# A change to a kernel

A Trainium2 kernel in Tile. Each change is traced through the code before it is run; then its result is given, and at the end why.

## The inputs

From the reference program:

~~~python
kernel_name = 'mk_xattn_ffn_d1_seqx_r4_c0eb26'
~~~

The reference program's inputs, by name, type and shape:

~~~text
x: float32 [8, 112, 512]
ctx_1024: float32 [8, 375, 256]
L0_xattn_Wq: float32 [512, 2048]
L0_xattn_Wk: float32 [256, 2048]
L0_xattn_Wv: float32 [256, 2048]
L0_xattn_Wo: float32 [2048, 512]
L0_xattn_gq: float32 [128]
L0_xattn_gk: float32 [128]
L0_ffn_W1: float32 [2048, 512]
L0_ffn_B1: float32 [2048]
L0_ffn_W2: float32 [512, 2048]
L0_ffn_B2: float32 [512]
~~~

## The kernel

This version passes the check below.

~~~python
import math
from contextlib import ExitStack
import concourse.bass as bass
import concourse.tile as tile
from concourse import mybir
from concourse.masks import make_identity
from concourse._compat import with_exitstack
F32 = mybir.dt.float32
BF16 = mybir.dt.bfloat16
I32 = mybir.dt.int32
AF = mybir.ActivationFunctionType
ALU = mybir.AluOpType
AX = mybir.AxisListType
PSUM = bass.MemoryType.PSUM
EPS = 1e-5
Q = 127.0
MAGIC = 12582912.0
RSQRT_SEED = float(0x5F3759DF)
ENG = mybir.EngineType
ORDERED = (ENG.PE, ENG.DVE, ENG.Activation, ENG.SP)
LOG_EXP = "natural_log_exp_and_others"
@with_exitstack
def xattn_ffn_kernel(
    ctx: ExitStack,
    tc: tile.TileContext,
    x: bass.AP,
    cT: bass.AP,
    wq: bass.AP,
    wk: bass.AP,
    wv: bass.AP,
    wo: bass.AP,
    gq: bass.AP,
    gk: bass.AP,
    w1T: bass.AP,
    b1: bass.AP,
    w2T: bass.AP,
    b2: bass.AP,
    out: bass.AP,
):
    nc = tc.nc
    P = 128
    B, S, C = x.shape
    CC, SK = cT.shape[1:]
    INNER = wq.shape[1]
    D = gq.shape[0]
    F = w1T.shape[1]
    KC, KCC, KF = C // P, CC // P, F // P
    HG = 4
    NG = INNER // (HG * D)
    GW = HG * D
    NJ = 3
    SKP = NJ * P
    ROWS = [min(P, SK - j * P) for j in range(NJ)]
    BK = 32
    NB = P // BK
    HB = BK // 2
    NF = S // HB
    BP = 2
    NPAIR = B // BP
    TP = BP * S
    NW = 512
    PIECE = 2048
    NP = KC * F // PIECE
    block = nc.cur_bb.bb
    first = len(block.instructions)
    def in_written_order():
        last = {}
        edge = mybir.DependencyInfo(mybir.DependencyClass.NoSync, mybir.DependencyReason.DATA)
        for ins in list(block.instructions)[first:]:
            if ins.engine in ORDERED:
                if ins.engine in last:
                    tc.add_manual_dep(ins, last[ins.engine], edge, reason="order")
                last[ins.engine] = ins.name
    const = ctx.enter_context(tc.tile_pool(name="const", bufs=1))
    small = ctx.enter_context(tc.tile_pool(name="small", bufs=3))
    wpool = ctx.enter_context(tc.tile_pool(name="wpool", bufs=1))
    work = ctx.enter_context(tc.tile_pool(name="work", bufs=2))
    ffn = ctx.enter_context(tc.tile_pool(name="ffn", bufs=1))
    dram = ctx.enter_context(tc.tile_pool(name="dram", bufs=2, space=bass.MemoryType.DRAM))
    ps_mm = ctx.enter_context(tc.tile_pool(name="ps_mm", bufs=3, space=PSUM))
    ps_tr = ctx.enter_context(tc.tile_pool(name="ps_tr", bufs=1, space=PSUM))
    ps_sc = ctx.enter_context(tc.tile_pool(name="ps_sc", bufs=4, space=PSUM))
    def mm_tile(name):
        return ps_mm.tile([P, NW], F32, tag="mm", name=name)
    def tr_tile(name):
        return ps_tr.tile([P, NW], F32, tag="tr", name=name)
    def trh_tile(name, i):
        pool, tag = ((ps_tr, "tr"), (ps_mm, "mm"))[i % 2]
        return pool.tile([P, 2 * NW], BF16, tag=tag, name=name)
    nc.scalar.preload_act_table_set(LOG_EXP)
    ident = const.tile([P, P], F32, name="ident")
    make_identity(nc, ident)
    ident_h = const.tile([P, P], BF16, name="ident_h")
    nc.vector.tensor_copy(ident_h, ident)
    ones = const.tile([P, 1], F32, name="ones")
    nc.vector.memset(ones, 1.0)
    eps = const.tile([P, 1], F32, name="eps")
    nc.vector.memset(eps, EPS)
    eps_d = const.tile([P, 1], F32, name="eps_d")
    nc.vector.memset(eps_d, D * EPS)
    gq_sb = const.tile([D, 1], F32, name="gq_sb")
    gk_sb = const.tile([D, 1], F32, name="gk_sb")
    gqk = const.tile([D, 1], F32, name="gqk")
    w1q = const.tile([P, KC, F], BF16, name="w1q")
    w2q = const.tile([P, KF, C], BF16, name="w2q")
    absw1 = const.tile([P, 1], F32, name="absw1")
    absw2 = const.tile([P, 1], F32, name="absw2")
    b1_sb = const.tile([S, F], F32, name="b1_sb")
    b2_sb = const.tile([S, C], F32, name="b2_sb")
    def rsqrt(y, ss, rows, n, scale, eps_t):
        a = small.tile([P, 16], F32, tag="rs_a", name="rs_a")[:rows, :n]
        g = small.tile([P, 16], F32, tag="rs_g", name="rs_g")[:rows, :n]
        t = small.tile([P, 16], F32, tag="rs_t", name="rs_t")[:rows, :n]
        u = small.tile([P, 16], F32, tag="rs_u", name="rs_u")[:rows, :n]
        nc.scalar.activation(t, ss, AF.Ln, bias=eps_t[:rows], scale=scale)
        nc.vector.tensor_scalar(a, ss, scale, eps_t[:rows], ALU.mult, ALU.add)
        nc.scalar.activation(g, t, AF.Exp, scale=-0.5)
        nc.vector.tensor_tensor(u, g, g, ALU.mult)
        nc.vector.scalar_tensor_tensor(u, u, -0.5, a, ALU.mult, ALU.mult)
        nc.vector.scalar_tensor_tensor(y, u, 1.5, g, ALU.add, ALU.mult)
    def layernorm_stats(src, mv):
        st = small.tile([S, 6], F32, tag="bn", name="bn")
        nc.vector.bn_stats(out=st, in_=src)
        nc.vector.bn_aggr(out=mv, in_=st)
    def quant_scale(absmax, rows):
        s = small.tile([P, 1], F32, tag="qs", name="qs")[:rows]
        nc.vector.reciprocal(s, absmax)
        nc.vector.tensor_scalar(s, s, Q, None, ALU.mult)
        return s
    p_bufs = []
    for n in range(HG):
        p_bufs.append(const.tile([P, SKP], F32, name=f"probs_{n}"))
        nc.vector.memset(p_bufs[n], 0.0)
    def load_wq(g):
        wq_t = wpool.tile([P, KC, GW], F32, tag="wq", name=f"wq_{g}")
        nc.sync.dma_start(
            out=wq_t, in_=wq[:, bass.ts(g % NG, GW)].rearrange("(k p) n -> p k n", p=P)
        )
        return wq_t
    def load_wk(g):
        wk_t = wpool.tile([P, KCC, GW], F32, tag="wk", name=f"wk_{g}", bufs=2)
        nc.sync.dma_start(
            out=wk_t, in_=wk[:, bass.ts(g % NG, GW)].rearrange("(k p) n -> p k n", p=P)
        )
        return wk_t
    def load_wvo(g):
        cols = bass.ts(g % NG, GW)
        wv_t = wpool.tile([P, KCC, GW], F32, tag="wv", name=f"wv_{g}")
        wo_t = wpool.tile([P, HG, C], F32, tag="wo", name=f"wo_{g}")
        nc.sync.dma_start(out=wv_t, in_=wv[:, cols].rearrange("(k p) n -> p k n", p=P))
        nc.sync.dma_start(out=wo_t, in_=wo[cols, :].rearrange("(h p) c -> p h c", p=P))
        return wv_t, wo_t
    def load_ctx(b):
        t = work.tile([P, KCC, SKP], F32, tag="cT", name=f"cT_{b}", bufs=3)
        nc.vector.memset(t[:, :, SK:], 0.0)
        nc.sync.dma_start(out=t[:, :, :SK], in_=cT[b].rearrange("(k p) s -> p k s", p=P))
        return t
    def load_x(p, tag):
        t = work.tile([S, BP, C], F32, tag=tag, name=f"{tag}_{p}", bufs=1)
        nc.sync.dma_start(out=t, in_=x[p * BP : (p + 1) * BP].rearrange("b s c -> s b c"))
        return t
    def weight_piece(srcT, width, i, tag):
        st = ffn.tile([P, PIECE], F32, tag="hid", name=f"stage_{tag}_{i}")
        n_k = PIECE // width
        nc.sync.dma_start(
            out=st.rearrange("p (k n) -> p k n", n=width),
            in_=srcT[i * n_k * P : (i + 1) * n_k * P, :].rearrange("(k p) n -> p k n", p=P),
        )
        return st
    def weight_absmax(srcT, width, i, pm, absmax, tag):
        st = weight_piece(srcT, width, i, f"{tag}_max")
        yield
        nc.vector.tensor_reduce(pm[:, i : i + 1], st, AX.X, ALU.max, apply_absolute_value=True)
        if i == NP - 1:
            pm1 = small.tile([P, 1], F32, tag="pm1", name=f"pm1_{tag}")
            nc.vector.tensor_reduce(pm1, pm, AX.X, ALU.max)
            nc.gpsimd.partition_all_reduce(absmax, pm1, P, bass.bass_isa.ReduceOp.max)
    def weight_quantize(srcT, width, i, absmax, dst, tag):
        st = weight_piece(srcT, width, i, f"{tag}_q")
        yield
        nc.vector.tensor_scalar(st, st, quant_scale(absmax, P), MAGIC, ALU.mult, ALU.add)
        nc.vector.tensor_scalar(dst[:, bass.ts(i, PIECE)], st, MAGIC, Q, ALU.subtract, ALU.min)
    weight_jobs = []
    for srcT, width, absmax, dst, tag in (
        (w1T, F, absw1, w1q.rearrange("p k n -> p (k n)"), "w1"),
        (w2T, C, absw2, w2q.rearrange("p k n -> p (k n)"), "w2"),
    ):
        pm = const.tile([P, NP], F32, name=f"pm_{tag}")
        for i in range(NP):
            weight_jobs.append(lambda a=(srcT, width, i, pm, absmax, tag): weight_absmax(*a))
        for i in range(NP):
            weight_jobs.append(lambda a=(srcT, width, i, absmax, dst, tag): weight_quantize(*a))
    def normed_tokens(p, x_t):
        mv = small.tile([S, BP, 2], F32, tag="mv", name=f"mv_{p}")
        for i in range(BP):
            layernorm_stats(x_t[:, i, :], mv[:, i, :])
            yield
        rstd = small.tile([S, BP], F32, tag="rstd", name=f"rstd_{p}")
        rsqrt(rstd, mv[:, :, 1], S, BP, 1.0, eps)
        yield
        xns = []
        for i in range(BP):
            xn = x_t[:, i, :]
            nc.vector.tensor_scalar(xn, xn, mv[:, i, 0:1], rstd[:, i : i + 1], ALU.subtract, ALU.mult)
            xns.append(xn)
        yield xns
    def channels_first(p, i, xn, xnT):
        pt = tr_tile(f"pxn_{p}_{i}")
        for k in range(KC):
            nc.tensor.transpose(pt[:, k * S : (k + 1) * S], xn[:, k * P : (k + 1) * P], ident[:S, :S])
        nc.scalar.copy(
            xnT[:, :, i * S : (i + 1) * S], pt[:, : KC * S].rearrange("p (k s) -> p k s", s=S)
        )
    def context_rows(b, cT_t):
        c_t = work.tile([P, NJ, CC], F32, tag="c", name=f"c_{b}", bufs=3)
        for j0, j1 in ((0, 2), (2, 3)):
            pt = tr_tile(f"pc_{b}_{j0}")
            for j in range(j0, j1):
                for k in range(KCC):
                    nc.tensor.transpose(
                        pt[:, (j - j0) * CC + k * P : (j - j0) * CC + (k + 1) * P],
                        cT_t[:, k, j * P : (j + 1) * P], ident,
                    )
            nc.scalar.copy(
                c_t[:, j0:j1, :].rearrange("p j c -> p (j c)"), pt[:, : (j1 - j0) * CC]
            )
            yield c_t
    queried = {}
    def queries(G, wq_t, xnT, h0):
        if h0 == 0:
            queried[G] = [work.tile([D, HG, TP], F32, tag="qT", name=f"qT_{G}"), None, []]
        pq = mm_tile(f"pq_{G}_{h0}")
        for h in range(h0, h0 + 2):
            for k in range(KC):
                nc.tensor.matmul(
                    pq[:, (h - h0) * TP : (h - h0 + 1) * TP], wq_t[:, k, h * D : (h + 1) * D],
                    xnT[:, k, :], start=(k == 0), stop=(k == KC - 1),
                )
        sq = work.tile([D, 2, TP], F32, tag="qsq", name=f"qsq_{G}_{h0}")
        nc.scalar.activation(sq.rearrange("p h t -> p (h t)"), pq[:, : 2 * TP], AF.Square)
        queried[G][2].append(sq)
        yield
        nc.vector.tensor_scalar(
            queried[G][0][:, h0 : h0 + 2, :].rearrange("p h t -> p (h t)"), pq[:, : 2 * TP],
            gqk, None, ALU.mult,
        )
    def query_sums(G):
        pss = ps_sc.tile([P, NW], F32, tag="sc", name=f"pss_{G}")
        for h in range(HG):
            for i in range(BP):
                col = i * HG + h
                nc.tensor.matmul(
                    pss[:S, col : col + 1], queried[G][2][h // 2][:, h % 2, i * S : (i + 1) * S], ones,
                    start=True, stop=True,
                )
        yield
        rq = work.tile([S, BP * HG], F32, tag="rq", name=f"rq_{G}")
        rsqrt(rq, pss[:S, : BP * HG], S, BP * HG, 1.0, eps_d)
        queried[G][1] = rq
    def keys(u, cT_t, wk_t):
        kk = work.tile([P, NJ, GW], F32, tag="kk", name=f"kk_{u}")
        ss = small.tile([P, NJ, HG], F32, tag="kss", name=f"kss_{u}")
        for j in range(NJ):
            pk = mm_tile(f"pkk_{u}_{j}")
            for k in range(KCC):
                nc.tensor.matmul(
                    pk[:, :GW], cT_t[:, k, j * P : (j + 1) * P], wk_t[:, k, :],
                    start=(k == 0), stop=(k == KCC - 1),
                )
            nc.scalar.copy(kk[:, j, :], pk[:, :GW])
            sq = work.tile([P, GW], F32, tag="ksq", name=f"ksq_{u}_{j}")
            nc.scalar.activation(sq, pk[:, :GW], AF.Square)
            nc.vector.tensor_reduce(ss[:, j, :], sq.rearrange("p (h d) -> p h d", d=D), AX.X, ALU.add)
            yield
        rk = small.tile([P, NJ, HG], F32, tag="rk", name=f"rk_{u}")
        rsqrt(rk.rearrange("p j h -> p (j h)"), ss.rearrange("p j h -> p (j h)"), P, NJ * HG, 1.0 / D, eps)
        yield
        kz = work.tile([P, NB, NJ, HG, BK], F32, tag="kz", name=f"kz_{u}", bufs=1)
        for j in range(NJ):
            kv = kk[:, j, :].rearrange("p (h d) -> p h d", d=D)
            nc.vector.tensor_tensor(kv, kv, rk[:, j, :].unsqueeze(2).to_broadcast([P, HG, D]), ALU.mult)
            nc.vector.transpose(
                kz[:, :, j, :, :].rearrange("p a h r -> p h a r"),
                kk[:, j, :].rearrange("p (h a r) -> p h a r", h=HG, r=BK),
            )
            if j == NJ - 1:
                kd = dram.tile([NB, BK, NB, NJ * HG * BK], F32, tag="kd", name=f"kd_{u}")
                for i in range(NB):
                    nc.sync.dma_start(
                        out=kd[:, :, i, :].rearrange("a d n -> d a n"),
                        in_=kz[i * BK : (i + 1) * BK, :, :, :, :].rearrange("d a j h r -> d a (j h r)"),
                    )
                kds[u] = kd
            yield
    def fetch_keys(u, kd):
        kT = work.tile([D, NB, NJ, HG, BK], F32, tag="kT", name=f"kT_{u}")
        nc.sync.dma_start(
            out=kT.rearrange("p i j h r -> p (i j h r)"), in_=kd.rearrange("a d i n -> (a d) (i n)")
        )
        return kT
    def attention_probs(u, qT, rq, kT):
        i = u % BP
        sc, total = [], small.tile([S, HG], F32, tag="total", name=f"total_{u}")
        for h in range(HG):
            sc.append(ps_sc.tile([P, NW], F32, tag="sc", name=f"sc_{u}_{h}"))
            nc.tensor.matmul(
                sc[h][:S, : SKP].rearrange("p (j i r) -> p j i r", j=NJ, r=BK), qT[:, h, i * S : (i + 1) * S],
                kT[:, :, :, h, :].rearrange("p i j r -> p j i r"), start=True, stop=True,
            )
        for h0 in range(0, HG, 2):
            scale = rq[:, i * HG + h0 : i * HG + h0 + 2]
            top = small.tile([S, 2], F32, tag="top", name=f"top_{u}_{h0}")
            for h in range(2):
                nc.vector.tensor_reduce(top[:, h : h + 1], sc[h0 + h][:S, :SK], AX.X, ALU.max, negate=True)
            bias = small.tile([S, 2], F32, tag="bias", name=f"bias_{u}_{h0}")
            nc.vector.tensor_tensor(bias, top, scale, ALU.mult)
            for h in range(2):
                nc.scalar.activation(
                    p_bufs[h0 + h][:S, :SK], sc[h0 + h][:S, :SK], AF.Exp, bias=bias[:, h : h + 1],
                    scale=scale[:, h : h + 1], accum_out=total[:, h0 + h : h0 + h + 1],
                )
        yield
        inv = small.tile([S, HG], F32, tag="inv", name=f"inv_{u}")
        nc.vector.reciprocal(inv, total)
        yield
        for h in range(HG):
            nc.scalar.mul(p_bufs[h][:S, :SK], p_bufs[h][:S, :SK], inv[:, h : h + 1])
    def send_probs(u):
        pz = work.tile([P, NB, 2, NJ, HG, HB], F32, tag="pz", name=f"pz_{u}", bufs=1)
        for h in range(HG):
            nc.vector.transpose(
                pz[:, :, :, :, h, :].rearrange("p a f j q -> p j a f q"),
                p_bufs[h].rearrange("p (j a r) -> p j a r", j=NJ, r=BK),
            )
        pd = dram.tile([NB, BK, NF, NJ * HG * HB], F32, tag="pd", name=f"pd_{u}")
        for i in range(NB):
            n = min(2, NF - 2 * i)
            nc.sync.dma_start(
                out=pd[:, :, 2 * i : 2 * i + n, :].rearrange("a r f n -> r a (f n)"),
                in_=pz[i * BK : (i + 1) * BK, :, :n, :, :, :].rearrange("r a f j h q -> r a (f j h q)"),
            )
        return pd
    def probs_tile(u):
        return work.tile([P, NF, NJ, HG, HB], F32, tag="pT", name=f"pT_{u}")
    def fetch_probs(u, pd):
        pT = probs_tile(u)
        nc.sync.dma_start(
            out=pT.rearrange("p f j h q -> p (f j h q)"), in_=pd.rearrange("a r f n -> (a r) (f n)")
        )
        return pT
    def probs_T(u):
        pT = probs_tile(u)
        for h in range(HG):
            pp = mm_tile(f"pp_{u}_{h}")
            for j in range(NJ):
                nc.tensor.transpose(
                    pp[:, j * S : (j + 1) * S], p_bufs[h][:S, j * P : (j + 1) * P], ident[:S, :S]
                )
            dst = pT[:, :, :, h, :].rearrange("p f j q -> p j f q")
            src = pp[:, : NJ * S].rearrange("p (j f q) -> p j f q", j=NJ, q=HB)
            if h % 2:
                nc.vector.tensor_copy(dst, src)
            else:
                nc.scalar.copy(dst, src)
        return pT
    weighed = {}
    def weigh_context(u, c_t, pT, k):
        G, i = divmod(u, BP)
        if (i, k) == (0, 0):
            weighed[G] = work.tile([P, KCC, HG, BP, S], F32, tag="wc", name=f"wc_{G}", bufs=1)
        pu = mm_tile(f"pu_{u}_{k}")
        for j in range(NJ):
            nc.tensor.matmul(
                pu[:, : HG * S], c_t[: ROWS[j], j, k * P : (k + 1) * P],
                pT[: ROWS[j], :, j, :, :].rearrange("p f h q -> p f (h q)"),
                start=(j == 0), stop=(j == NJ - 1),
            )
        yield
        nc.scalar.copy(
            weighed[G][:, k, :, i, :].rearrange("p h (f q) -> p f h q", q=HB),
            pu[:, : HG * S].rearrange("p (f h q) -> p f h q", h=HG, q=HB),
        )
    oTs, aTs = {}, {}
    def values(G, wv_t, h0, i=None):
        if G not in oTs:
            oTs[G] = work.tile([D, HG, TP], F32, tag="oT", name=f"oT_{G}", bufs=1)
        wc = weighed[G]
        lo, n = (0, TP) if i is None else (i * S, S)
        step = NW // n
        po = mm_tile(f"po_{G}_{h0}_{lo}")
        for h in range(h0, h0 + step):
            for k in range(KCC):
                nc.tensor.matmul(
                    po[:, (h - h0) * n : (h - h0 + 1) * n], wv_t[:, k, h * D : (h + 1) * D],
                    wc[:, k, h, :, :].rearrange("p b s -> p (b s)")[:, lo : lo + n],
                    start=(k == 0), stop=(k == KCC - 1),
                )
        nc.scalar.copy(
            oTs[G][:, h0 : h0 + step, lo : lo + n],
            po[:, : step * n].rearrange("p (h t) -> p h t", t=n),
        )
    def project_out(G, wo_t, c0, i=None):
        p, g = divmod(G, NG)
        if p not in aTs:
            aTs[p] = work.tile([P, KC, TP], F32, tag="aT", name=f"aT_{p}", bufs=1)
        lo, n = (0, TP) if i is None else (i * S, S)
        step = NW // n
        pw = mm_tile(f"pw_{G}_{c0}_{lo}")
        for c in range(c0, c0 + step):
            for h in range(HG):
                nc.tensor.matmul(
                    pw[:, (c - c0) * n : (c - c0 + 1) * n], wo_t[:, h, c * P : (c + 1) * P],
                    oTs[G][:, h, lo : lo + n], start=(h == 0), stop=(h == HG - 1),
                )
        yield
        dst = aTs[p][:, c0 : c0 + step, lo : lo + n]
        src = pw[:, : step * n].rearrange("p (c t) -> p c t", t=n)
        if g == 0:
            nc.vector.tensor_copy(dst, src)
        else:
            nc.vector.tensor_tensor(dst, dst, src, ALU.add)
    def row_absmax(src, name):
        m = small.tile([S, 1], F32, tag="rowmax", name=name)
        nc.vector.tensor_reduce(m, src, AX.X, ALU.max, apply_absolute_value=True)
        return m
    def dequant_scale(m, absw, name):
        d = small.tile([S, 1], F32, tag="deq", name=name, bufs=4)
        nc.vector.tensor_scalar(d, m, absw[:S], 1.0 / (Q * Q), ALU.mult, ALU.mult)
        return d
    def quantize_rows(dst, t, absmax):
        nc.vector.tensor_scalar(t, t, quant_scale(absmax, S), MAGIC, ALU.mult, ALU.add)
        nc.vector.tensor_scalar(dst, t, MAGIC, Q, ALU.subtract, ALU.min)
    def transpose_rows(dst, src, k0, n, name, i=0):
        pt = trh_tile(f"{name}_{k0}", i)
        for k in range(k0, k0 + n):
            nc.tensor.transpose(
                pt[:, (k - k0) * S : (k - k0 + 1) * S], src[:, k * P : (k + 1) * P], ident_h[:S, :S]
            )
        nc.vector.tensor_copy(dst[:, k0 : k0 + n, :].rearrange("p k s -> p (k s)"), pt[:, : n * S])
    def residual(p, i, x2):
        pa = tr_tile(f"pa_{p}_{i}")
        for c in range(KC):
            nc.tensor.transpose(pa[:S, c * P : (c + 1) * P], aTs[p][:, c, i * S : (i + 1) * S], ident)
        nc.vector.tensor_tensor(x2[:, i, :], x2[:, i, :], pa[:S, :C], ALU.add)
    class FeedForward:
        def __init__(self, p, i, x2):
            self.p, self.i, self.x2 = p, i, x2[:, i, :]
            self.all_x2 = x2
            self.n = f"{p}_{i}"
        def add(self):
            residual(self.p, self.i, self.all_x2)
        def stats(self, mv, rstd):
            self.mv, self.rstd = mv, rstd
        def quantize_in(self):
            n = self.n
            xn = ffn.tile([S, C], F32, tag="y", name=f"xn2_{n}")
            nc.vector.tensor_scalar(xn, self.x2, self.mv[:, 0:1], self.rstd, ALU.subtract, ALU.mult)
            m = row_absmax(xn, f"m1_{n}")
            self.d1 = dequant_scale(m, absw1, f"d1_{n}")
            self.xq = ffn.tile([S, C], BF16, tag="xq", name=f"xq_{n}")
            quantize_rows(self.xq, xn, m)
        def turn_in(self, i=0):
            self.xqT = ffn.tile([P, KC, S], BF16, tag="xqT", name=f"xqT_{self.n}")
            transpose_rows(self.xqT, self.xq, 0, KC, f"pxq_{self.n}", i)
        def bias_out(self):
            nc.vector.tensor_tensor(self.x2, self.x2, b2_sb, ALU.add)
        def hidden(self, n):
            if n == 0:
                self.hid = ffn.tile([P, PIECE], F32, tag="hid", name=f"hid_{self.n}")[:S, :]
            cols = bass.ts(n, NW)
            ph = mm_tile(f"ph_{self.n}_{n}")
            for k in range(KC):
                nc.tensor.matmul(
                    ph[:S, :], self.xqT[:, k, :], w1q[:, k, cols], start=(k == 0), stop=(k == KC - 1)
                )
            yield
            nc.vector.scalar_tensor_tensor(
                self.hid[:, cols], ph[:S, :], self.d1, b1_sb[:, cols], ALU.mult, ALU.add
            )
        def gelu(self):
            nc.scalar.activation(self.hid, self.hid, AF.Gelu_apprx_tanh)
            nc.scalar.preload_act_table_set(LOG_EXP)
        def largest(self):
            self.m = row_absmax(self.hid, f"m2_{self.n}")
            self.d2 = dequant_scale(self.m, absw2, f"d2_{self.n}")
        def quantize_hidden(self):
            self.hq = ffn.tile([S, F], BF16, tag="hq", name=f"hq_{self.n}")
            quantize_rows(self.hq, self.hid, self.m)
            self.hqT = ffn.tile([P, KF, S], BF16, tag="hqT", name=f"hqT_{self.n}")
        def turn_hidden(self, half, i=0):
            transpose_rows(self.hqT, self.hq, half * KF // 2, KF // 2, f"phq_{self.n}", i)
        def output(self):
            py = mm_tile(f"py_{self.n}")
            for k in range(KF):
                nc.tensor.matmul(
                    py[:S, :C], self.hqT[:, k, :], w2q[:, k, :], start=(k == 0), stop=(k == KF - 1)
                )
            yield
            y = ffn.tile([S, C], F32, tag="y", name=f"y_{self.n}")
            nc.vector.scalar_tensor_tensor(y, py[:S, :C], self.d2, self.x2, ALU.mult, ALU.add)
            nc.sync.dma_start(out=out[self.p * BP + self.i], in_=y)
    def pair_stats(p, x2):
        mv = small.tile([S, BP, 2], F32, tag="mv2", name=f"mv2_{p}", bufs=2)
        rstd = small.tile([S, BP], F32, tag="rstd2", name=f"rstd2_{p}", bufs=2)
        for i in range(BP):
            layernorm_stats(x2[:, i, :], mv[:, i, :])
        rsqrt(rstd, mv[:, :, 1], S, BP, 1.0, eps)
        return [(mv[:, i, :], rstd[:, i : i + 1]) for i in range(BP)]
    NGG = NPAIR * NG
    NU = NGG * BP
    cTs, cs, kds, kTs, pTs, pds = {}, {}, {}, {}, {}, {}
    wqs, wks, wvos, xs, xnTs = {}, {}, {}, {}, {}
    def batch_of(u):
        return u // (NG * BP) * BP + u % BP
    def run(gen):
        for _ in gen:
            pass
    def make_keys(u):
        return keys(u, cTs[batch_of(u)], wks[u // BP]) if u < NU else iter(())
    jobs = iter(weight_jobs)
    staged = []
    def weight_job():
        if staged:
            run(staged.pop())
        job = next(jobs, None)
        if job is not None:
            staged.append(job())
            next(staged[0])
    wks[0] = load_wk(0)
    cTs[0] = load_ctx(0)
    xs[0] = load_x(0, "x1")
    cTs[1] = load_ctx(1)
    wqs[0] = load_wq(0)
    nc.sync.dma_start(out=gq_sb, in_=gq.rearrange("(d o) -> d o", o=1))
    nc.sync.dma_start(out=gk_sb, in_=gk.rearrange("(d o) -> d o", o=1))
    wks[1] = load_wk(1)
    xnTs[0] = work.tile([P, KC, TP], F32, tag="xnT", name="xnT_0")
    tok = normed_tokens(0, xs[0])
    k0, k1, k2 = make_keys(0), make_keys(1), make_keys(2)
    next(k0)
    next(k0)
    next(tok)
    next(k0)
    next(tok)
    next(k0)
    next(tok)
    xns = next(tok)
    next(k1)
    next(k0)
    next(k1)
    channels_first(0, 0, xns[0], xnTs[0])
    next(k0)
    next(k1)
    channels_first(0, 1, xns[1], xnTs[0])
    next(k0)
    next(k1)
    nc.vector.tensor_tensor(gqk, gq_sb, gk_sb, ALU.mult)
    next(k2)
    q0 = queries(0, wqs[0], xnTs[0], 0)
    q1 = queries(0, wqs[0], xnTs[0], 2)
    next(q0)
    next(k1)
    run(q0)
    next(k2)
    next(k1)
    next(k2)
    next(q1)
    kTs[0] = fetch_keys(0, kds.pop(0))
    next(k1)
    next(k2)
    run(q1)
    wqs[1] = load_wq(1)
    c0, c1 = context_rows(0, cTs[0]), context_rows(1, cTs[1])
    cs[0] = next(c0)
    ssum = query_sums(0)
    next(ssum)
    next(k2)
    run(ssum)
    run(c0)
    next(k2)
    cs[1] = next(c1)
    next(k2)
    kTs[1] = fetch_keys(1, kds.pop(1))
    run(c1)
    ff, x2 = [], None
    for u in range(NU):
        G, i = divmod(u, BP)
        p, g = divmod(G, NG)
        at = (g, i)
        end = u == NU - 1
        fed = bool(ff)
        at_probs = attention_probs(u, *queried[G][:2], kTs.pop(u))
        next(at_probs)
        if u > 0 and u + 1 < NU:
            kTs[u + 1] = fetch_keys(u + 1, kds.pop(u + 1))
        if u > 0:
            pTs[u - 1] = fetch_probs(u - 1, pds.pop(u - 1))
        pu = []
        if u > 1:
            pu = [weigh_context(u - 2, cs[batch_of(u - 2)], pTs[u - 2], k) for k in range(KCC)]
            next(pu[0])
        if fed:
            if at == (1, 1):
                ff[0].quantize_in()
            elif at == (2, 1):
                ff[0].quantize_hidden()
            elif at == (3, 0):
                ff[1].quantize_in()
            elif at == (3, 1):
                ff[1].largest()
                if p == NPAIR - 1:
                    ff[1].quantize_hidden()
        if p + 1 < NPAIR and at == (2, 0):
            tok = normed_tokens(p + 1, xs[p + 1])
            next(tok)
            next(tok)
            next(tok)
        next(at_probs)
        for w in pu[:1]:
            run(w)
        if p + 1 < NPAIR and at == (2, 1):
            xnTs[p + 1] = work.tile([P, KC, TP], F32, tag="xnT", name=f"xnT_{p + 1}")
            channels_first(p + 1, 0, xns[0], xnTs[p + 1])
        if at == (0, 1) and p > 0:
            crows = context_rows(p * BP + 1, cTs[p * BP + 1])
            next(crows)
        if at == (3, 1) and p + 1 < NPAIR:
            crows = context_rows(p * BP + 2, cTs[p * BP + 2])
            next(crows)
        for w in pu[1:]:
            next(w)
        run(at_probs)
        for w in pu[1:]:
            run(w)
        pTs.pop(u - 2, None)
        if not end:
            pds[u] = send_probs(u)
        if fed and at == (1, 1):
            ff[0].bias_out()
        if fed and at == (3, 0):
            ff[1].bias_out()
        if 2 <= u <= 10:
            weight_job()
        if u == 9:
            nc.sync.dma_start(out=b1_sb, in_=b1.partition_broadcast(S))
            nc.sync.dma_start(out=b2_sb, in_=b2.partition_broadcast(S))
        if i == 0 and G > 0:
            wvos[G - 1] = load_wvo(G - 1)
        if i == 0 and G + 2 < NGG:
            wks[G + 2] = load_wk(G + 2)
        if i == 1 and G + 2 < NGG:
            wqs[G + 2] = load_wq(G + 2)
        if p + 1 < NPAIR:
            if at == (1, 0):
                xs[p + 1] = load_x(p + 1, "x1")
                cTs[(p + 1) * BP] = load_ctx((p + 1) * BP)
            if at == (2, 0):
                cTs[(p + 1) * BP + 1] = load_ctx((p + 1) * BP + 1)
        kg = make_keys(u + 2) if u > 0 else iter(())
        turn = None
        if fed and at == (2, 1):
            turn = ff[0]
        if fed and at == (0, 0):
            turn = ff[1]
        next(kg, None)
        if p + 1 < NPAIR and at == (2, 1):
            channels_first(p + 1, 1, xns[1], xnTs[p + 1])
        if (at == (0, 1) and p > 0) or (at == (3, 1) and p + 1 < NPAIR):
            cs[p * BP + 1 + (g > 0)] = next(crows)
            run(crows)
        next(kg, None)
        if turn:
            turn.turn_hidden(0)
        next(kg, None)
        if turn:
            turn.turn_hidden(1)
        if fed and at == (1, 1):
            ff[0].turn_in()
        if fed and at == (3, 0):
            ff[1].turn_in()
        next(kg, None)
        def hidden_two(f, n):
            h = [f.hidden(m) for m in (n, n + 1)]
            next(h[0])
            next(h[1])
            return h
        if i == 0:
            q = [queries(G + 1, wqs[G + 1], xnTs[(G + 1) // NG], h0) for h0 in (0, 2)] if G + 1 < NGG else []
            hs = []
            for a in q[:1]:
                next(a)
            next(kg, None)
            for a in q[:1]:
                run(a)
            if fed and at == (1, 0):
                ff[0].add()
            if fed and at == (3, 0):
                hs = hidden_two(ff[1], 0)
            if fed and at == (0, 0):
                o = ff[1].output()
                next(o)
            next(kg, None)
            for h in hs:
                run(h)
            for a in q[1:]:
                next(a)
            next(kg, None)
            for a in q[1:]:
                run(a)
            if fed and at == (0, 0):
                run(o)
                ff = []
            if fed and at == (1, 0):
                ff[1].add()
                for f, s in zip(ff, pair_stats(p - 1, x2)):
                    f.stats(*s)
            if fed and at == (3, 0):
                hs = hidden_two(ff[1], 2)
                for h in hs:
                    run(h)
                ff[1].gelu()
        else:
            v = wvos.get(G - 1)
            hs = []
            if v:
                values(G - 1, v[0], 0)
            next(kg, None)
            if fed and at == (1, 1):
                hs = hidden_two(ff[0], 0)
            for h in hs:
                run(h)
            next(kg, None)
            if v:
                values(G - 1, v[0], 2)
            if fed and at == (1, 1):
                hs = hidden_two(ff[0], 2)
            if fed and at == (2, 1):
                o = ff[0].output()
                next(o)
            ss_next = query_sums(G + 1) if G + 1 < NGG else iter(())
            next(ss_next, None)
            if fed and end:
                ff[1].turn_hidden(0)
                ff[1].turn_hidden(1)
            for h in hs:
                run(h)
            run(ss_next)
            next(kg, None)
            if fed and at == (1, 1):
                ff[0].gelu()
            pw = [project_out(G - 1, v[1], c0) for c0 in (0, 2)] if v else []
            for w in pw[:1]:
                next(w)
            if fed and at == (2, 1):
                run(o)
            for w in pw[:1]:
                run(w)
            for w in pw[1:]:
                run(w)
            if fed and end:
                run(ff[1].output())
            wvos.pop(G - 1, None)
            if v and g == 0:
                x2 = load_x(p - 1, "x2")
                ff = [FeedForward(p - 1, n, x2) for n in range(BP)]
        if fed:
            if at == (2, 0):
                ff[0].largest()
            if at == (3, 1) and not end:
                ff[1].quantize_hidden()
        if p + 1 < NPAIR and at == (2, 0):
            xns = next(tok)
        if 2 <= u <= 10:
            weight_job()
    last = NGG - 1
    p = NPAIR - 1
    wv_t, wo_t = load_wvo(last)
    x2 = load_x(p, "x2")
    ff = [FeedForward(p, i, x2) for i in range(BP)]
    stats = []
    for i in range(BP):
        stats.append((
            small.tile([S, 2], F32, tag="mv3", name=f"mv3_{i}", bufs=2),
            small.tile([S, 1], F32, tag="rstd3", name=f"rstd3_{i}", bufs=2),
        ))
        ff[i].stats(*stats[i])
    def norm(i):
        ff[i].add()
        layernorm_stats(ff[i].x2, stats[i][0])
        rsqrt(stats[i][1], stats[i][0][:, 1:2], S, 1, 1.0, eps)
    for k in range(KCC):
        run(weigh_context(NU - 2, cs[batch_of(NU - 2)], pTs[NU - 2], k))
    pTs[NU - 1] = probs_T(NU - 1)
    values(last, wv_t, 0, 0)
    run(weigh_context(NU - 1, cs[batch_of(NU - 1)], pTs[NU - 1], 0))
    run(project_out(last, wo_t, 0, 0))
    run(weigh_context(NU - 1, cs[batch_of(NU - 1)], pTs[NU - 1], 1))
    norm(0)
    ff[0].quantize_in()
    values(last, wv_t, 0, 1)
    run(project_out(last, wo_t, 0, 1))
    ff[0].turn_in()
    m4s = [small.tile([S, F // NW], F32, tag="m4", name=f"m4_{i}", bufs=2) for i in range(BP)]
    def activate(f, n, m4):
        cols = bass.ts(n, NW)
        run(f.hidden(n))
        nc.scalar.activation(f.hid[:, cols], f.hid[:, cols], AF.Gelu_apprx_tanh)
    def piece_max(f, n, m4):
        nc.vector.tensor_reduce(
            m4[:, n : n + 1], f.hid[:, bass.ts(n, NW)], AX.X, ALU.max, apply_absolute_value=True
        )
    def end_scale(f, m4):
        f.m = small.tile([S, 1], F32, tag="rowmax", name=f"m2_{f.n}")
        nc.vector.tensor_reduce(f.m, m4, AX.X, ALU.max)
        f.qs = quant_scale(f.m, S)
        f.d2 = dequant_scale(f.m, absw2, f"d2_{f.n}")
        f.hq = ffn.tile([S, F], BF16, tag="hq", name=f"hq_{f.n}")
        f.hqT = ffn.tile([P, KF, S], BF16, tag="hqT", name=f"hqT_{f.n}")
    def end_piece(f, n):
        cols = bass.ts(n, NW)
        nc.vector.tensor_scalar(f.hid[:, cols], f.hid[:, cols], f.qs, MAGIC, ALU.mult, ALU.add)
        nc.vector.tensor_scalar(f.hq[:, cols], f.hid[:, cols], MAGIC, Q, ALU.subtract, ALU.min)
        pt = trh_tile(f"phq_{f.n}_{n}", n)
        for k in range(NW // P):
            nc.tensor.transpose(
                pt[:, k * S : (k + 1) * S], f.hq[:, n * NW + k * P : n * NW + (k + 1) * P], ident_h[:S, :S]
            )
        nc.scalar.copy(
            f.hqT[:, n * (NW // P) : (n + 1) * (NW // P), :].rearrange("p k s -> p (k s)"),
            pt[:, : NW // P * S],
        )
    norm(1)
    activate(ff[0], 0, m4s[0])
    ff[1].quantize_in()
    activate(ff[0], 1, m4s[0])
    ff[1].turn_in()
    activate(ff[0], 2, m4s[0])
    piece_max(ff[0], 0, m4s[0])
    activate(ff[0], 3, m4s[0])
    for n in range(1, F // NW):
        piece_max(ff[0], n, m4s[0])
    end_scale(ff[0], m4s[0])
    for n in range(F // NW):
        end_piece(ff[0], n)
    ff[0].bias_out()
    o = ff[0].output()
    activate(ff[1], 0, m4s[1])
    activate(ff[1], 1, m4s[1])
    next(o)
    piece_max(ff[1], 0, m4s[1])
    activate(ff[1], 2, m4s[1])
    piece_max(ff[1], 1, m4s[1])
    activate(ff[1], 3, m4s[1])
    run(o)
    for n in range(2, F // NW):
        piece_max(ff[1], n, m4s[1])
    end_scale(ff[1], m4s[1])
    for n in range(F // NW):
        end_piece(ff[1], n)
    ff[1].bias_out()
    run(ff[1].output())
    in_written_order()
def kernel(**inputs):
    import numpy as np
    import concourse.bacc as bacc
    from concourse.bass_utils import run_bass_kernel_spmd
    given = {
        "x": inputs["x"],
        "ctxT": np.asarray(inputs["ctx_1024"]).transpose(0, 2, 1),
        "wq": inputs["L0_xattn_Wq"],
        "wk": inputs["L0_xattn_Wk"],
        "wv": inputs["L0_xattn_Wv"],
        "wo": inputs["L0_xattn_Wo"],
        "gq": inputs["L0_xattn_gq"],
        "gk": inputs["L0_xattn_gk"],
        "w1T": np.asarray(inputs["L0_ffn_W1"]).T,
        "b1": inputs["L0_ffn_B1"],
        "w2T": np.asarray(inputs["L0_ffn_W2"]).T,
        "b2": inputs["L0_ffn_B2"],
    }
    nc = bacc.Bacc("TRN2", target_bir_lowering=False, num_devices=1)
    arrays, args = {}, []
    for name, a in given.items():
        a = np.ascontiguousarray(a)
        arrays[f"in_{name}"] = a
        args.append(nc.dram_tensor(f"in_{name}", a.shape, mybir.dt.from_np(a.dtype), kind="ExternalInput").ap())
    shape = np.shape(inputs["x"])
    args.append(nc.dram_tensor("out_0", shape, F32, kind="ExternalOutput").ap())
    with tile.TileContext(nc) as tc:
        xattn_ffn_kernel(tc, *args)
    r = run_bass_kernel_spmd(nc, [arrays], core_ids=[0])
    return r.results[0]["out_0"]
~~~

## The check

Each version is built for the chip and then run in the instruction-level simulator with its race detector on. The run must end, and the outputs must be finite and agree with the reference within bounds. A version can fail by a data race, a semaphore race, a deadlock, NaN or inf, wrong values, a read of memory that it has not written, or a refusal by the build. The simulator fills memory that was never written with NaN and refuses most reads of bytes that still belong to an earlier tile. Tile gives a tile its slot at its first write; tiles of one tag take their slots in the order in which the code first writes them, while other ready work may be reordered; a deadlock over slots is found when the kernel is built. The race detector takes semaphore waits and drains, with what follows from them, as order. Queue order serves between TensorE's matmuls and transposes, except in the row-tile case below; on another engine it does not order a compute instruction's write after an earlier compute instruction's read, whatever the distance. It also counts as data races, when nothing orders them, two engines on one PSUM bank and 32-partition quadrant, reads included; two matmuls from different row tiles of one tiling mode into one bank and quadrant; and two Pool instructions in which different Q7 cores both read or both write the same 16 partitions, the cores being counted from each operand's start partition. A wait on an engine's compute instruction covers its earlier compute instructions. Most reads of SBUF or PSUM bytes last written under another tensor's name are refused, padding included.

## Change 1, to the kernel above

~~~diff
--- before.py
+++ after.py
@@ -639,7 +639,7 @@
             ff[0].bias_out()
         if fed and at == (3, 0):
             ff[1].bias_out()
-        if 2 <= u <= 10:
+        if 4 <= u <= 10:
             weight_job()
         if u == 9:
             nc.sync.dma_start(out=b1_sb, in_=b1.partition_broadcast(S))
@@ -669,11 +669,9 @@
             cs[p * BP + 1 + (g > 0)] = next(crows)
             run(crows)
         next(kg, None)
+        next(kg, None)
         if turn:
             turn.turn_hidden(0)
-        next(kg, None)
-        if turn:
-            turn.turn_hidden(1)
         if fed and at == (1, 1):
             ff[0].turn_in()
         if fed and at == (3, 0):
@@ -692,18 +690,20 @@
             next(kg, None)
             for a in q[:1]:
                 run(a)
+            if turn:
+                turn.turn_hidden(1, 1)
             if fed and at == (1, 0):
                 ff[0].add()
             if fed and at == (3, 0):
                 hs = hidden_two(ff[1], 0)
-            if fed and at == (0, 0):
-                o = ff[1].output()
-                next(o)
             next(kg, None)
             for h in hs:
                 run(h)
             for a in q[1:]:
                 next(a)
+            if fed and at == (0, 0):
+                o = ff[1].output()
+                next(o)
             next(kg, None)
             for a in q[1:]:
                 run(a)
@@ -725,6 +725,8 @@
             if v:
                 values(G - 1, v[0], 0)
             next(kg, None)
+            if turn:
+                turn.turn_hidden(1, 1)
             if fed and at == (1, 1):
                 hs = hidden_two(ff[0], 0)
             for h in hs:
@@ -734,11 +736,11 @@
                 values(G - 1, v[0], 2)
             if fed and at == (1, 1):
                 hs = hidden_two(ff[0], 2)
+            ss_next = query_sums(G + 1) if G + 1 < NGG else iter(())
+            next(ss_next, None)
             if fed and at == (2, 1):
                 o = ff[0].output()
                 next(o)
-            ss_next = query_sums(G + 1) if G + 1 < NGG else iter(())
-            next(ss_next, None)
             if fed and end:
                 ff[1].turn_hidden(0)
                 ff[1].turn_hidden(1)
@@ -770,7 +772,7 @@
                 ff[1].quantize_hidden()
         if p + 1 < NPAIR and at == (2, 0):
             xns = next(tok)
-        if 2 <= u <= 10:
+        if 1 <= u <= 10:
             weight_job()
     last = NGG - 1
     p = NPAIR - 1
~~~

### Trace

1. The hunks in order.
   - Hunk 1: first `weight_job()` gate goes from `2 <= u` to `4 <= u`; touches tag "hid", `pm`, `absw1/2`, `w1q/w2q`.
   - Hunk 2: a `next(kg, None)` moves above `turn.turn_hidden(0)`; `turn_hidden(1)` leaves this place.
   - Hunk 3 (`i == 0`): `turn.turn_hidden(1, 1)` after `run(a)` of q[:1]; `ff[1].output()` start moves below q[1]'s matmuls. Tags "mm" (tile `py` included), `hqT`.
   - Hunk 4 (`i == 1`): `turn_hidden(1, 1)` after `values(G - 1, v[0], 0)` and one `next(kg)`.
   - Hunk 5: `query_sums` start moves before `ff[0].output()`; tags "sc", "mm".
   - Hunk 6: second gate goes from `2 <= u` to `1 <= u`.

2. Do all weight jobs still run? `range(F // NW)` and the half-split fit F = 2048 with C = 512, so KC = 4 and NP = 4·2048/2048 = 4. Jobs: 2·(4+4) = 16. Each call finishes the staged job and stages the next, so 17 calls are needed. Old: 9+9 = 18. New: 7 (u=4..10) + 10 (u=1..10) = 17. Call 17, late in u=10, runs `staged.pop()` for job 16 and finds no new job. The count is exact.

3. Is anything consumed sooner? `ff` is created at u=9 ((0,1), p=1); `fed` first acts usefully at (1,0), u=10, with `add` and `pair_stats` only. `absw1` is first read in `quantize_in` at (1,1), u=11; `w1q` in `hidden` at u=11; `w2q` at (2,1), u=13. All come after call 17. `b1_sb`, `b2_sb` load at u=9 as before.

4. The "hid" slot, bufs=1: at u=1 job 1 stages; at u=2 its reduce is written, then piece 2's DMA. Each piece is read before the next first write: `run(staged.pop())` precedes `staged.append(job())`. On SP, piece n+1's DMA waits for a DVE read that needs only piece n's earlier DMA. The last trip is read at u=10, and `hid` is first written at u=11. No cycle.

5. Does the key generator still reach its store? `keys` yields 3 + 1 + 3 = 7 times, and `kds[u] = kd` runs on the seventh. New main part: one, two, the added one, and the one after `turn_in`, making 4; each branch has 3 more. Total 7, so `kds.pop(u + 1)` finds its entry.

6. Is `hqT` whole when `output` reads it? At (2,1): `quantize_hidden` allocates `hqT`; half 0 in the common part, half 1 after `values`, then `next(o)` later. At (0,0): ff[1] was quantized at the previous (3,1); half 0, then half 1 after q[0], and `next(o)` after q[1]. Both halves precede all KF matmuls, and `turn` keeps its object past `ff = []`.

7. New PSUM operand: `trh_tile(..., 1)` takes ps_mm as [128, 1024] BF16 = 2048 bytes, one bank, the same size as the F32 tile. Eight transposes write 8·S columns, S ≤ 128, so at most 1024. Each writes all 128 partitions, and `tensor_copy` reads `pt[:, : n * S]`, exactly those bytes. The copy is a VectorE read, which the Trainium skill (PSUM) allows at any dtype; the bf16 pairs are contiguous with even S. Later users begin with `start=True`, which clears stale bits.

8. Could three mm slots jam? At (0,0): pk0–pk2 are read inside their steps, pq0 by `run(a)`, then phq by its immediate copy, then pq1 and py both open. Two open tiles; pq1's DVE read and py's DVE read follow before another mm tile is first written. At (2,1): po is copied at once, phq at once, the second po at once, then py and pw[0] open: two. `run(o)` and pw[0]'s read precede pw[1]. Every slot wait points to a read written earlier.

9. The "tr" slot: at (2,1) `channels_first` ends with a scalar copy before half 0's transposes; half 0 ends with a DVE copy. At (0,0) nothing else holds it.

10. Hunk 5: `pss` takes a "sc" slot whose older readers are the max reductions and the exps already issued by `attention_probs`. PE issues pss matmuls then py; `run(ss_next)` reads pss before `run(o)`. pss needs `queried[G+1][2]`, filled at the i=0 trip. Order of pss and py has no mutual dependency, and they sit in different banks.

11. The last pair: at (3,1), `turn` is None, and the `end` lines are unaltered. The tail after the loop uses ps_mm with no tile left open.

12. Nothing found. The riskiest new access is the bf16 transpose into ps_mm between q[0] and q[1]; it is closed by the immediate `nc.vector.tensor_copy(dst..., pt[:, : n * S])`. The exact 17-call budget is the other narrow place, closed by the count. The version should pass.

Verdict before the run: it passes the check (chance of passing: 95 in 100).

### Result

The version passed the check.

## Why change 1 passed

A near version deadlocked:

~~~text
DeadlockException: Deadlock detected!
Tile ph_0_0_3_2145 (needed by I-2146, InstMatmult from kernel.py::473) is waiting for a slot of tag 'mm' of pool 'ps_mm' (bufs=3); all of that tag's slots are held by ph_0_0_0_2120, ph_0_0_1_2125, ph_0_0_2_2140.
Tile hid_0_0_2119 (needed by I-2130, InstTensorScalarPtr from kernel.py::477) is waiting for a slot of tag 'hid' of pool 'ffn' (bufs=1); all of that tag's slots are held by stage_w2_q_2_1998.
If the tiles on a line above must be live at the same time, raise bufs= for their tag or give some of them another tag.
  line 891, in kernel: with tile.TileContext(nc) as tc:
~~~

From that version to this one:

~~~diff
--- before.py
+++ after.py
@@ -640,5 +640,5 @@
         if fed and at == (3, 0):
             ff[1].bias_out()
-        if 4 <= u <= 9:
+        if 4 <= u <= 10:
             weight_job()
         if u == 9:
@@ -773,5 +773,5 @@
         if p + 1 < NPAIR and at == (2, 0):
             xns = next(tok)
-        if 2 <= u <= 12:
+        if 1 <= u <= 10:
             weight_job()
     last = NGG - 1
~~~

The risky place is the single `hid` slot, which the weight stages share with `FeedForward.hidden`. There are 16 weight jobs, and each `weight_job()` finishes the staged piece before staging the next, so 17 calls are needed. All 17 must come before `hidden` first writes `hid` at u=11.

Here `if 4 <= u <= 10:` gives 7 calls and `if 1 <= u <= 10:` gives 10. Call 17 comes at the end of u=10, runs the last stage's reads through `run(staged.pop())`, and stages nothing.

The near version also makes 17 calls: 6 from `4 <= u <= 9` and 11 from `2 <= u <= 12`. Only 15 of them come by the end of u=10, so job 15, `stage_w2_q_2`, is staged and unread. Its read is written at the end of u=11, after the `hidden` pieces. `in_written_order` keeps that order on VectorE. The `hid` write therefore waits for a slot that only a later VectorE instruction frees. The unread `ph_0_0_0`, `ph_0_0_1` and `ph_0_0_2` then fill `mm`, and `ph_0_0_3` waits too. The code and the message together give the rule; Tile stopped at the build, so nothing reached a chip.

The trace in hindsight. The forecast was right. Step 4 decided it: the last stage "is read at u=10, and `hid` is first written at u=11"; step 2 supplies the count, 7 + 10 = 17. Recounting finds that both hold. Step 5's seven generator steps, step 7's 2048-byte bank and step 8's two open `mm` tiles also agree with the code. Step 3 is false in one detail: `absw1` is first read by `quant_scale(absmax, P)` in `weight_quantize`, which runs in call 6 at u=5, not in `quantize_in` at u=11. For the same reason step 4's "needs only piece n's earlier DMA" leaves out `absmax` on the quantize trips. Neither slip changes the verdict, because call 5 writes the reduction into `absw1` before call 6 reads it. Step 12 ranks the bf16 transpose first and puts the call budget second; the near version's deadlock shows that the date of the last call matters as much as the total, since both versions make 17. The result settles the slot doubts of steps 4, 8 and 9 for the build, and nothing about the chip.

To carry over. When calls that stage tiles through a one-slot tag are moved between gates, count the calls made before the other user of that tag first writes it, as well as the total. The last staged tile's read must be written before that first write when the engine's order is fixed.
